# Attention edge pass: the block-to-block carry of the softmax state handed from the Vector engine to GpSimd, with a new semaphore and its call sites in the block loop and the tail

A Trainium2 kernel in raw Bass, reviewed for correctness before it was run.

## The reference

~~~python
import numpy as np
import jax
import jax.numpy as jnp
def _softmax(x, axis=-1):
    return jax.nn.softmax(x, axis=axis)
def _gelu(x):
    return jax.nn.gelu(x, approximate=True)
def _silu(x):
    return jax.nn.silu(x)
def _sigmoid(x):
    return jax.nn.sigmoid(x)
def _layernorm(x, axis=-1, eps=1e-05):
    m = jnp.mean(x, axis=axis, keepdims=True)
    v = jnp.var(x, axis=axis, keepdims=True)
    return (x - m) / jnp.sqrt(v + eps)
def _scatter_add(tgt, idx, src, axis=0):
    return tgt.at[idx].add(src)
def _segment_sum(src, seg, n):
    return jax.ops.segment_sum(src, seg, n)
kernel_name = 'mk_gnn_preln_d4_gnn_r32_810f37'
def setup_inputs(seed: int=0):
    np.random.seed(seed)
    _w = jnp.asarray
    def _rec_inputs():
        import jax
        import jax.numpy as jnp
        _gk = jax.random.key(seed)
        x = -0.0009044 + 1 * jax.random.normal(jax.random.fold_in(_gk, 1), (3125, 16), jnp.float32)
        _s = jax.random.randint(jax.random.fold_in(_gk, 2), (50000,), 0, 3125, jnp.int32)
        _d = jax.random.randint(jax.random.fold_in(_gk, 3), (50000,), 0, 3125, jnp.int32)
        _loop = jnp.arange(3125, dtype=jnp.int32)
        src = jnp.concatenate([_s, _d, _loop])
        dst = jnp.concatenate([_d, _s, _loop])
        _o = jnp.argsort(dst, stable=True)
        src = src[_o]
        dst = dst[_o]
        edge_attr_16 = -3.57403e-05 + 0.999761 * jax.random.normal(jax.random.fold_in(_gk, 12), (103125, 16), jnp.float32)
        return (x, src, dst, edge_attr_16)
    x, src, dst, edge_attr_16 = _rec_inputs()
    def _L0_gnn_setup():
        import jax, jax.numpy as jnp
        import numpy as np
        N_NODES = 3125
        N_EDGES = 100000
        FEAT = 16
        HID = 64
        key = jax.random.key(seed)
        ks = jax.random.split(key, 8)
        x = jax.random.normal(ks[0], (N_NODES, FEAT), dtype=jnp.float32)
        edge_index = jax.random.randint(ks[1], (2, N_EDGES), 0, N_NODES, dtype=jnp.int64)
        W1 = jax.random.normal(ks[2], (FEAT, HID), dtype=jnp.float32) * (1.0 / np.sqrt(FEAT))
        b1 = jax.random.normal(ks[3], (HID,), dtype=jnp.float32) * 0.01
        W2 = jax.random.normal(ks[4], (HID, HID), dtype=jnp.float32) * (1.0 / np.sqrt(HID))
        b2 = jax.random.normal(ks[5], (HID,), dtype=jnp.float32) * 0.01
        W3 = jax.random.normal(ks[6], (HID, FEAT), dtype=jnp.float32) * (1.0 / np.sqrt(HID))
        b3 = jax.random.normal(ks[7], (FEAT,), dtype=jnp.float32) * 0.01
        return {'x': x, 'edge_index': edge_index, 'W1': W1, 'b1': b1, 'W2': W2, 'b2': b2, 'W3': W3, 'b3': b3}
    _L0_gnn_all = _L0_gnn_setup()
    _L0_gnn_in = {k: v for k, v in _L0_gnn_all.items() if k in ('W1', 'b1', 'W2', 'b2', 'W3', 'b3')}
    del _L0_gnn_all
    def _L1_gnn_setup():
        import jax, jax.numpy as jnp
        import numpy as np
        N_NODES = 50000
        N_EDGES = 25000
        F_IN = 16
        F_OUT = 16
        HID = 256
        def _glorot(key, shape):
            fan_in, fan_out = (shape[0], shape[1])
            lim = np.sqrt(6.0 / (fan_in + fan_out)).astype(np.float32)
            return jax.random.uniform(key, shape, jnp.float32, -lim, lim)
        key = jax.random.key(seed)
        ks = jax.random.split(key, 12)
        x = jax.random.normal(ks[0], (N_NODES, F_IN), jnp.float32)
        edge_index = jax.random.randint(ks[1], (2, N_EDGES), 0, N_NODES, jnp.int64 if jax.config.jax_enable_x64 else jnp.int32)
        return {'x': x, 'edge_index': edge_index, 'pre_w1': _glorot(ks[2], (F_IN, HID)), 'pre_b1': jnp.zeros((HID,), jnp.float32), 'pre_w2': _glorot(ks[3], (HID, HID)), 'pre_b2': jnp.zeros((HID,), jnp.float32), 'conv_w': _glorot(ks[4], (HID, HID)), 'conv_b': jnp.zeros((HID,), jnp.float32), 'post_w1': _glorot(ks[5], (2 * HID, HID)), 'post_b1': jnp.zeros((HID,), jnp.float32), 'post_w2': _glorot(ks[6], (HID, F_OUT)), 'post_b2': jnp.zeros((F_OUT,), jnp.float32)}
    _L1_gnn_all = _L1_gnn_setup()
    _L1_gnn_in = {k: v for k, v in _L1_gnn_all.items() if k in ('pre_w1', 'pre_b1', 'pre_w2', 'pre_b2', 'conv_w', 'conv_b', 'post_w1', 'post_b1', 'post_w2', 'post_b2')}
    del _L1_gnn_all
    def _L2_gnn_setup():
        import jax, jax.numpy as jnp
        import numpy as np
        N_NODES = 3125
        key = jax.random.key(seed)
        k1, k2, k3 = jax.random.split(key, 3)
        features = jax.random.normal(k1, (N_NODES, 16), dtype=jnp.float32)
        src = jax.random.randint(k2, (156250,), 0, N_NODES, dtype=jnp.int64)
        dst = jax.random.randint(k3, (156250,), 0, N_NODES, dtype=jnp.int64)
        return {'features': features, 'src': src, 'dst': dst}
    _L2_gnn_all = _L2_gnn_setup()
    _L2_gnn_in = {k: v for k, v in _L2_gnn_all.items() if k in ()}
    del _L2_gnn_all
    def _L3_gnn_setup():
        import jax, jax.numpy as jnp
        import numpy as np
        N_NODES = 30000
        N_EDGES = 9375
        IN_FEATS = 16
        OUT_FEATS = 16
        EDGE_DIM = 16
        key = jax.random.key(seed)
        ks = jax.random.split(key, 8)
        feat = jax.random.normal(ks[0], (N_NODES, IN_FEATS), dtype=jnp.float32)
        efeat = jax.random.normal(ks[1], (N_EDGES, EDGE_DIM), dtype=jnp.float32)
        W_msg = jax.random.normal(ks[2], (EDGE_DIM, IN_FEATS * OUT_FEATS), dtype=jnp.float32) * 0.1
        b_msg = jnp.zeros((IN_FEATS * OUT_FEATS,), dtype=jnp.float32)
        W_attn = jax.random.normal(ks[3], (EDGE_DIM, IN_FEATS * OUT_FEATS), dtype=jnp.float32) * 0.1
        b_attn = jnp.zeros((IN_FEATS * OUT_FEATS,), dtype=jnp.float32)
        src = jax.random.randint(ks[4], (N_EDGES,), 0, N_NODES, dtype=jnp.int32)
        dst = jax.random.randint(ks[5], (N_EDGES,), 0, N_NODES, dtype=jnp.int32)
        return {'feat': feat, 'efeat': efeat, 'W_msg': W_msg, 'b_msg': b_msg, 'W_attn': W_attn, 'b_attn': b_attn, 'src': src, 'dst': dst}
    _L3_gnn_all = _L3_gnn_setup()
    _L3_gnn_in = {k: v for k, v in _L3_gnn_all.items() if k in ('W_msg', 'b_msg', 'W_attn', 'b_attn')}
    del _L3_gnn_all
    return {'x': x, 'src': src, 'dst': dst, 'edge_attr_16': edge_attr_16, 'L0_gnn_W1': _L0_gnn_in['W1'], 'L0_gnn_b1': _L0_gnn_in['b1'], 'L0_gnn_W2': _L0_gnn_in['W2'], 'L0_gnn_b2': _L0_gnn_in['b2'], 'L0_gnn_W3': _L0_gnn_in['W3'], 'L0_gnn_b3': _L0_gnn_in['b3'], 'L1_gnn_pre_w1': _L1_gnn_in['pre_w1'], 'L1_gnn_pre_b1': _L1_gnn_in['pre_b1'], 'L1_gnn_pre_w2': _L1_gnn_in['pre_w2'], 'L1_gnn_pre_b2': _L1_gnn_in['pre_b2'], 'L1_gnn_conv_w': _L1_gnn_in['conv_w'], 'L1_gnn_conv_b': _L1_gnn_in['conv_b'], 'L1_gnn_post_w1': _L1_gnn_in['post_w1'], 'L1_gnn_post_b1': _L1_gnn_in['post_b1'], 'L1_gnn_post_w2': _L1_gnn_in['post_w2'], 'L1_gnn_post_b2': _L1_gnn_in['post_b2'], 'L3_gnn_W_msg': _L3_gnn_in['W_msg'], 'L3_gnn_b_msg': _L3_gnn_in['b_msg'], 'L3_gnn_W_attn': _L3_gnn_in['W_attn'], 'L3_gnn_b_attn': _L3_gnn_in['b_attn']}
def reference(x, src, dst, edge_attr_16, L0_gnn_W1, L0_gnn_b1, L0_gnn_W2, L0_gnn_b2, L0_gnn_W3, L0_gnn_b3, L1_gnn_pre_w1, L1_gnn_pre_b1, L1_gnn_pre_w2, L1_gnn_pre_b2, L1_gnn_conv_w, L1_gnn_conv_b, L1_gnn_post_w1, L1_gnn_post_b1, L1_gnn_post_w2, L1_gnn_post_b2, L3_gnn_W_msg, L3_gnn_b_msg, L3_gnn_W_attn, L3_gnn_b_attn):
    import jax
    import jax.numpy as jnp
    def _L0_gnn_ref(x, edge_index, W1, b1, W2, b2, W3, b3):
        import jax, jax.numpy as jnp
        import numpy as np
        N_NODES = 3125
        N_EDGES = 100000
        FEAT = 16
        HID = 64
        N = x.shape[0]
        loops = jnp.arange(N, dtype=edge_index.dtype)
        row = jnp.concatenate([edge_index[0], loops])
        col = jnp.concatenate([edge_index[1], loops])
        deg = jax.ops.segment_sum(jnp.ones_like(col, dtype=x.dtype), col, num_segments=N)
        deg_inv_sqrt = jnp.where(deg > 0, jax.lax.rsqrt(jnp.maximum(deg, 1e-12)), 0.0)
        norm = deg_inv_sqrt[row] * deg_inv_sqrt[col]
        def gcn_layer(h, W, b):
            h = h @ W
            msg = norm[:, None] * h[row]
            agg = jax.ops.segment_sum(msg, col, num_segments=N)
            return agg + b
        h = jax.nn.relu(gcn_layer(x, W1, b1))
        h = jax.nn.relu(gcn_layer(h, W2, b2))
        return gcn_layer(h, W3, b3)
    def _L1_gnn_ref(x, edge_index, pre_w1, pre_b1, pre_w2, pre_b2, conv_w, conv_b, post_w1, post_b1, post_w2, post_b2):
        import jax, jax.numpy as jnp
        import numpy as np
        N_NODES = 50000
        N_EDGES = 25000
        F_IN = 16
        F_OUT = 16
        HID = 256
        def _glorot(key, shape):
            fan_in, fan_out = (shape[0], shape[1])
            lim = np.sqrt(6.0 / (fan_in + fan_out)).astype(np.float32)
            return jax.random.uniform(key, shape, jnp.float32, -lim, lim)
        h = jax.nn.relu(x @ pre_w1 + pre_b1) @ pre_w2 + pre_b2
        src, dst = (edge_index[0], edge_index[1])
        msg = jax.nn.relu(h[src] @ conv_w + conv_b)
        agg = jax.ops.segment_sum(msg, dst, num_segments=h.shape[0])
        h = jnp.concatenate([h, agg], axis=-1)
        out = jax.nn.relu(h @ post_w1 + post_b1) @ post_w2 + post_b2
        return jnp.tanh(out)
    def _L2_gnn_ref(features, src, dst):
        import jax, jax.numpy as jnp
        import numpy as np
        N_NODES = 3125
        n = features.shape[0]
        ones = jnp.ones(src.shape[0], dtype=features.dtype)
        out_deg = jnp.zeros(n, dtype=features.dtype).at[src].add(ones)
        out_deg = jnp.clip(out_deg, 1.0, None)
        in_deg = jnp.zeros(n, dtype=features.dtype).at[dst].add(ones)
        in_deg = jnp.clip(in_deg, 1.0, None)
        x = features * (out_deg ** (-0.5))[:, None]
        agg = jnp.zeros_like(features).at[dst].add(x[src])
        return agg * (in_deg ** (-0.5))[:, None]
    def _L3_gnn_ref(feat, efeat, W_msg, b_msg, W_attn, b_attn, src, dst):
        import jax, jax.numpy as jnp
        import numpy as np
        N_NODES = 30000
        N_EDGES = 9375
        IN_FEATS = 16
        OUT_FEATS = 16
        EDGE_DIM = 16
        N, in_f = feat.shape
        E = efeat.shape[0]
        w_m = (efeat @ W_msg + b_msg).reshape(E, in_f, -1)
        w_a = (efeat @ W_attn + b_attn).reshape(E, in_f, -1)
        h_src = feat[src][:, :, None]
        e1 = w_m * h_src
        e2 = w_a * h_src
        seg_max = jax.ops.segment_max(e2, dst, num_segments=N)
        ex = jnp.exp(e2 - seg_max[dst])
        denom = jax.ops.segment_sum(ex, dst, num_segments=N)
        attn = ex / denom[dst]
        ft = jax.ops.segment_sum(e1 * attn, dst, num_segments=N)
        return ft.sum(axis=1)
    edge_index = jnp.stack([src, dst])
    h = jnp.maximum(_layernorm(x, axis=-1), 0.0)
    x = x + _L0_gnn_ref(h, edge_index, L0_gnn_W1, L0_gnn_b1, L0_gnn_W2, L0_gnn_b2, L0_gnn_W3, L0_gnn_b3)
    h = jnp.maximum(_layernorm(x, axis=-1), 0.0)
    x = x + _L1_gnn_ref(h, edge_index, L1_gnn_pre_w1, L1_gnn_pre_b1, L1_gnn_pre_w2, L1_gnn_pre_b2, L1_gnn_conv_w, L1_gnn_conv_b, L1_gnn_post_w1, L1_gnn_post_b1, L1_gnn_post_w2, L1_gnn_post_b2)
    h = jnp.maximum(_layernorm(x, axis=-1), 0.0)
    x = x + _L2_gnn_ref(h, src, dst)
    h = jnp.maximum(_layernorm(x, axis=-1), 0.0)
    x = x + _L3_gnn_ref(h, edge_attr_16, L3_gnn_W_msg, L3_gnn_b_msg, L3_gnn_W_attn, L3_gnn_b_attn, src, dst)
    return x
_drawn_inputs = setup_inputs
def setup_inputs(seed=0):
    import zlib
    import numpy as np
    out = dict(_drawn_inputs(seed))
    spreads = {'L1_gnn_pre_b1': (0.0, 0.1),
     'L1_gnn_pre_b2': (0.0, 0.1),
     'L1_gnn_conv_b': (0.0, 0.1),
     'L1_gnn_post_b1': (0.0, 0.464),
     'L1_gnn_post_b2': (0.0, 0.8),
     'L3_gnn_b_msg': (0.0, 0.1),
     'L3_gnn_b_attn': (0.0, 0.677)}
    factors = {'L0_gnn_b1': 8.0, 'L0_gnn_b2': 8.0, 'L0_gnn_b3': 7.469}
    for name, (base, spread) in spreads.items():
        noise = np.random.default_rng([zlib.crc32(name.encode()), seed]).standard_normal(out[name].shape)
        drawn = base * np.exp(spread * noise) if base else spread * noise
        out[name] = jnp.asarray(drawn.astype(out[name].dtype))
    for name, factor in factors.items():
        out[name] = (out[name] * factor).astype(out[name].dtype)
    return out
~~~

## The kernel before

This version passed the check below.

Parts that the change does not touch are left out, as marked.

~~~python
from contextlib import ExitStack
import concourse.bass as bass
from concourse import mybir
F32 = mybir.dt.float32
BF16 = mybir.dt.bfloat16
I32 = mybir.dt.int32
ALU = mybir.AluOpType
ACT = mybir.ActivationFunctionType
X = mybir.AxisListType.X
P = 128
NODES = 3125
EDGES = 103125
F = 16
TILES = -(-NODES // P)
NPAD = TILES * P
EPAD = -(-EDGES // P) * P
HID0 = 64
HID1 = 256
LN_EPS = 1e-5
W = 16
STRIPS = -(-(NODES + 1) // W)
COLS = STRIPS * W
GROUP = 2 * P
GROUPS = EPAD // GROUP
PAIRS = GROUPS + STRIPS - 1
RUNS = 2
HOTS = 5
BODY = 8 * HOTS
CELLS = 4 * HOTS
TURNS = -(-PAIRS // BODY)
RUN = TURNS * BODY // RUNS
PAIR_TILES = -(-TURNS * BODY // P)
QW = TILES * W
HALFQ = QW // 2
BANKS = 8
CHUNKS = 7
CW = COLS // CHUNKS
SLOTS = 4
GSTEPS = -(-(EPAD + (SLOTS - 1) * (NODES + 1)) // (SLOTS * P))
GTOTAL = GSTEPS * P
BG = 5
BLK = BG * SLOTS
BLOCKS = GSTEPS // BG
TURN = 4
TURNS_IN_CHUNK = 4
CH = F * F
ROW = 3 * CH
KE = 2 * F
SPARE = NPAD - 1
GORDER = 2 * CHUNKS * TURNS_IN_CHUNK * TURN
BIG = 1e30
FETCH0 = GORDER // TURN // 2 - 5
FAR = 1 << 20
# ... lines 54 to 56 left out
class Line:
# ... lines 58 to 65 left out
    def wait_all(self):
        self.eng.wait_ge(self.sem, self.n)
def bc(ap, axis, n):
    shape = list(ap.shape)
    shape.insert(axis, n)
    return ap.unsqueeze(axis).broadcast_to(shape)
def program(nc, io, out):
    with ExitStack() as ctx:
        def sem(name):
            return ctx.enter_context(nc.semaphore(name))
        def dram(name, shape, dt):
            return nc.dram_tensor(name, shape, dt, kind="Internal").ap()
        keep = {
            "last_row": ctx.enter_context(nc.sbuf_tensor("last_row", [P, TILES], I32)),
            "x": ctx.enter_context(nc.sbuf_tensor("x_sb", [P, TILES, F], F32)),
            "ident": ctx.enter_context(nc.sbuf_tensor("ident", [P, P], F32)),
            "ones": ctx.enter_context(nc.sbuf_tensor("ones", [P, P], F32)),
            "src": ctx.enter_context(nc.sbuf_tensor("src_order", [P, GORDER, SLOTS], mybir.dt.int16)),
# ... lines 84 to 97 left out
        with ExitStack() as graph:
            keep["edges"] = graph.enter_context(nc.sbuf_tensor("edges", [P, TILES, COLS + W], BF16))
            keep["deg"] = graph.enter_context(nc.sbuf_tensor("deg", [P, 3, TILES], F32))
            keep["indeg"] = graph.enter_context(nc.sbuf_tensor("indeg", [P, TILES], F32))
            keep["missing"] = graph.enter_context(nc.sbuf_tensor("missing", [P, GORDER, SLOTS], BF16))
            build_edges(nc, io, keep, d, sem)
            degrees(nc, io, keep, d, sem)
            with nc.sbuf_tensor("start", [P, GORDER], I32) as keep["start"]:
# ... lines 106 to 114 left out
def build_edges(nc, io, keep, d, sem):
    ident, ones, edges = keep["ident"], keep["ones"], keep["edges"]
    with ExitStack() as ctx:
        def sb(name, shape, dt=F32):
            return ctx.enter_context(nc.sbuf_tensor(name, shape, dt))
# ... lines 120 to 128 left out
        with ExitStack() as prep:
            def tb(name, shape, dt=F32):
                return prep.enter_context(nc.sbuf_tensor(name, shape, dt))
# ... lines 132 to 152 left out
            cuts = prep.enter_context(nc.psum_tensor("cuts", [P, GROUPS], F32))
            tr = prep.enter_context(nc.psum_tensor("tr", [P, PAIR_TILES, 4, P], F32))
            with nc.Block() as block:
# ... lines 156 to 187 left out
                def _(pe):
# ... lines 189 to 193 left out
                    for k in range(PAIR_TILES):
                        for s in range(2):
                            nc.tensor.transpose(tr[:, k, s, :], t1[:, k, s * P:(s + 1) * P], ident[:, :])
                            last = nc.tensor.transpose(tr[:, k, 2 + s, :], t2[:, k, s * P:(s + 1) * P], ident[:, :])
                        last.then_inc(b_pe, 1)
                @block.vector
                def _(dve):
# ... lines 201 to 263 left out
        acc = ctx.enter_context(nc.psum_tensor("acc", [P, BANKS, 512], F32))
# ... lines 265 to 314 left out
def degrees(nc, io, keep, d, sem):
    ident, ones, edges, deg, indeg = (keep[n] for n in ("ident", "ones", "edges", "deg", "indeg"))
    with ExitStack() as ctx:
        def sb(name, shape, dt=F32):
            return ctx.enter_context(nc.sbuf_tensor(name, shape, dt))
# ... lines 320 to 322 left out
        sums = ctx.enter_context(nc.psum_tensor("sums", [P, CHUNKS, 512], F32))
        turned = ctx.enter_context(nc.psum_tensor("turned", [P, TILES], F32))
# ... lines 325 to 361 left out
class Fetch:
    PAIRS = GORDER // TURN // 2
    def __init__(self, nc, ctx, io, keep, d, sem):
        self.nc, self.edge_rows, self.start, self.edges_order = nc, io["edge_rows"], keep["start"], d["edges_order"]
        self.ix = [ctx.enter_context(nc.sbuf_tensor(f"ix{v}", [P, TURN], I32)) for v in range(2)]
        self.got = [ctx.enter_context(nc.sbuf_tensor(f"got{v}", [P, TURN, SLOTS * KE], F32)) for v in range(2)]
# ... lines 368 to 380 left out
    def gather_again(self, pool, i, v):
        pool.wait_ge(self.gathered[v], i * (16 * TURN))
        pool.wait_ge(self.stored[v], i * 16)
        self.gather(pool, i, v)
    def store(self, sp, i, v):
        sp.wait_ge(self.gathered[v], i * (16 * TURN) + 16 * TURN)
        sp.dma_start(self.edges_order[bass.ds(i * (2 * P) + v * P, P), :],
                     self.got[v][:, :, :].rearrange("p g n -> p (g n)")).then_inc(self.stored[v], 16)
    def wait_stored(self, sp, pairs):
        for v in range(2):
            sp.wait_ge(self.stored[v], 16 * pairs)
def edge_groups(nc, io, keep, d, sem):
    ones, indeg, start, missing = keep["ones"], keep["indeg"], keep["start"], keep["missing"]
    with ExitStack() as ctx:
        def sb(name, shape, dt=F32):
            return ctx.enter_context(nc.sbuf_tensor(name, shape, dt))
# ... lines 397 to 411 left out
        small = ctx.enter_context(nc.psum_tensor("q_small", [P, 2, TILES], F32))
        hist = ctx.enter_context(nc.psum_tensor("q_hist", [P, 2, GSTEPS], F32))
        offs = ctx.enter_context(nc.psum_tensor("q_offs", [P, 2], F32))
# ... lines 415 to 537 left out
def layer0(nc, io, keep, d, sem, fetch):
    ident, ones, edges, deg, x = (keep[n] for n in ("ident", "ones", "edges", "deg", "x"))
    dis = deg[:, 0, :]
    with ExitStack() as ctx:
        def sb(name, shape, dt=F32):
            return ctx.enter_context(nc.sbuf_tensor(name, shape, dt))
# ... lines 544 to 554 left out
        acc = ctx.enter_context(nc.psum_tensor("acc0", [P, CHUNKS, 512], F32))
        small = ctx.enter_context(nc.psum_tensor("small0", [P, 512], F32))
# ... lines 557 to 560 left out
        with nc.Block() as block:
# ... lines 562 to 637 left out
            def _(dve):
# ... lines 639 to 664 left out
                for g, tiles in enumerate(G3):
# ... lines 666 to 671 left out
                    nc.vector.tensor_tensor(h[:, a:e, :], small[:, 0:(e - a) * F].rearrange("p (t f) -> p t f", f=F),
                                            bc(dis[:, a:e], 2, F), ALU.mult).then_inc(c_used, 1)
                dve.wait_ge(c_used, 2 * len(G1) + 2 * len(G3))
                v.add(nc.vector.memset(parts[:, :, 3 * F:2 * P], 0.0))
# ... lines 676 to 683 left out
def layer1_nodes(nc, io, keep, d, sem, fetch):
    ident, edges, x = keep["ident"], keep["edges"], keep["x"]
    PART = 5
    PN = PART * P
    HALF = PN // 2
    ROUNDS = TILES // PART
    with ExitStack() as ctx:
        def sb(name, shape, dt=F32):
            return ctx.enter_context(nc.sbuf_tensor(name, shape, dt))
# ... lines 693 to 698 left out
        low = ctx.enter_context(nc.psum_tensor("low1", [P, 4, 512], F32))
        high = ctx.enter_context(nc.psum_tensor("high1", [P, 4, 512], F32))
# ... lines 701 to 816 left out
def layer1_sum(nc, io, keep, d, sem):
    edges, deg, ident = keep["edges"], keep["deg"], keep["ident"]
    src_order, missing = keep["src"], keep["missing"]
    SCOLS = COLS // (2 * CHUNKS * TURNS_IN_CHUNK)
    with ExitStack() as ctx:
        def sb(name, shape, dt=F32):
            return ctx.enter_context(nc.sbuf_tensor(name, shape, dt))
# ... lines 824 to 828 left out
        acc = ctx.enter_context(nc.psum_tensor("acc1", [P, CHUNKS, 512], F32))
        tr = ctx.enter_context(nc.psum_tensor("tr1", [SLOTS * KE, TURN, P], F32))
# ... lines 831 to 841 left out
        with nc.Block() as block:
# ... lines 843 to 898 left out
            def _(act):
# ... lines 900 to 909 left out
                for f in range(2):
                    def whole(j):
                        chunk(j)
                        nc.scalar.copy(stage[:, :], acc[:, bass.ds(j - f * CHUNKS, 1), 0:CW]).then_inc(m_evac, 1)
                    chunks(act, f, whole)
                act.wait_ge(m_raw, 1)
# ... lines 916 to 943 left out
def layer1_post(nc, io, keep, d, sem):
    ident, x = keep["ident"], keep["x"]
    with ExitStack() as ctx:
        def sb(name, shape, dt=F32):
            return ctx.enter_context(nc.sbuf_tensor(name, shape, dt))
# ... lines 949 to 953 left out
        zps = ctx.enter_context(nc.psum_tensor("zps", [P, 4, 512], F32))
        ops = ctx.enter_context(nc.psum_tensor("ops", [F, 2, 512], F32))
        xps = ctx.enter_context(nc.psum_tensor("xps", [P, TILES * F], F32))
# ... lines 957 to 1021 left out
def layer2(nc, io, keep, d, sem):
    ident, ones, edges, deg, x = (keep[n] for n in ("ident", "ones", "edges", "deg", "x"))
    with ExitStack() as ctx:
        def sb(name, shape, dt=F32):
            return ctx.enter_context(nc.sbuf_tensor(name, shape, dt))
# ... lines 1027 to 1031 left out
        acc = ctx.enter_context(nc.psum_tensor("acc2", [P, CHUNKS, 512], F32))
        small = ctx.enter_context(nc.psum_tensor("small2", [P, TILES * F], F32))
        r_sel, r_dve, r_sq, r_sqd, r_parts, r_agg, r_evac, r_small, r_h, r_st, r_blank = (
            sem("r_" + s) for s in "sel dve sq sqd parts agg evac small h st blank".split())
        with nc.Block() as block:
# ... lines 1037 to 1063 left out
            def _(act):
                for n in range(2):
                    act.wait_ge(r_sq, n + 1)
                    nc.scalar.activation(mean[:, :], mean[:, :], ACT.Sqrt).then_inc(r_sqd, 1)
                    if n == 0:
                        for c in range(CHUNKS):
                            act.wait_ge(r_agg, c + 1)
                            nc.scalar.copy(agg[:, c * CW:(c + 1) * CW], acc[0:3 * F, c, 0:CW]).then_inc(r_evac, 1)
            @block.vector
            def _(dve):
# ... lines 1074 to 1076 left out
                layer_norm(dve, v, x, h, mean, cen, r_sq, r_sqd, 1)
                v.then(nc.vector.tensor_tensor(h[:, :, :], h[:, :, :], bc(deg[:, 1, :], 2, F), ALU.mult))
                split3(dve, v, h[:, :, :], cen[:, :, :], [parts[:, :, a * F:(a + 1) * F] for a in range(3)])
                nc.vector.tensor_copy(mean[:, :], deg[:, 1, :]).then_inc(r_parts, 1)
                dve.wait_ge(r_small, 1)
                v.then(nc.vector.tensor_tensor(h[:, :, :], small[:, :].rearrange("p (t f) -> p t f", f=F),
                                               bc(deg[:, 2, :], 2, F), ALU.mult))
                v.then(nc.vector.tensor_tensor(x[:, :, :], x[:, :, :], h[:, :, :], ALU.add))
                layer_norm(dve, v, x, h, mean, cen, r_sq, r_sqd, 2)
                nc.vector.tensor_copy(cen[:, :, :], h[:, :, :]).then_inc(r_h, 1)
class Steps:
    def __init__(self, eng, sem):
        self.eng, self.sem, self.n = eng, sem, 0
    def add(self, ins):
        ins.then_inc(self.sem, 1)
        self.n += 1
        return self.n
    def wait(self, n):
        self.eng.wait_ge(self.sem, n)
    def then(self, ins):
        self.wait(self.add(ins))
    def restart(self):
        self.wait(self.n)
        self.eng.sem_clear(self.sem)
        self.n = 0
def attention(nc, io, keep, d, sem, out):
    ident, ones, x = keep["ident"], keep["ones"], keep["x"]
    with ExitStack() as ctx:
        def sb(name, shape, dt=F32, c=ctx):
            return c.enter_context(nc.sbuf_tensor(name, shape, dt))
# ... lines 1107 to 1114 left out
def attention_masks(nc, keep, d, sem, marks, merge_row, head_row, flags):
    with ExitStack() as ctx:
        def sb(name, shape, dt=F32):
            return ctx.enter_context(nc.sbuf_tensor(name, shape, dt))
# ... lines 1119 to 1124 left out
        with nc.Block() as block:
# ... lines 1126 to 1135 left out
            def _(dve):
# ... lines 1137 to 1145 left out
                v.then(nc.vector.tensor_copy(marks[:, :, 1], same[:, :]))
                first, last = ids[:, 1, 0:1], ids[:, 1, GSTEPS - 1:GSTEPS]
                v.then(nc.vector.tensor_tensor(s[:, 0:1], first, last, ALU.is_equal))
                v.then(nc.vector.tensor_tensor(whole, s[:, 0:1], going, ALU.mult))
                v.then(nc.vector.tensor_scalar(t1[:, :], this, first, None, ALU.is_equal))
# ... lines 1151 to 1159 left out
def attention_edges(nc, io, keep, d, sem, marks, lastrow):
    src, ident = keep["src"], keep["ident"]
    VOPS = [(0, 4), (8, 12), (16, 20)]
    EARLY, LATE1, LATE3 = (4, 5, 6), (7,), (12, 13, 14, 15)
    BYACT = [*EARLY, *LATE1, *LATE3]
    ORDER = [4, 5, 0, 1, 2, 3, 6, 7, 8, 9, 10, 11, 12, 16, 17, 18, 19, 13, 14, 15]
    NV, NS = len(VOPS), len(BYACT)
    VBANKS = 4
    BYPE = 4
    SUM_READ = (3, 4, 6, 7)
    SUM_DONE = (2, 2, 3, 4)
    NM = 2
    assert BG == 5 and SLOTS == 4 and sorted(ORDER) == list(range(BLK))
    with ExitStack() as ctx:
        def sb(name, shape, dt=F32):
            return ctx.enter_context(nc.sbuf_tensor(name, shape, dt))
        KM = F + 2
        w = sb("w_edge", [P, 2 * CH])
        ef = [sb(f"ef{u}", [P, BG * P]) for u in range(2)]
        hs = [sb(f"hs{u}", [P, BLK, F]) for u in range(2)]
        gix = [sb(f"gix{u}", [P, BLK], I32) for u in range(2)]
        mk = [sb(f"mk{u}", [P, BG, NM]) for u in range(2)]
        e = [sb(f"e{u}", [P, BLK, 2 * CH]) for u in range(2)]
        states = [sb(f"states{u}", [P, BG, 2 * CH]) for u in range(2)]
        shifts = [sb(f"shifts{u}", [P, BG, CH]) for u in range(2)]
        scale = [sb(f"scale{u}", [P, CH]) for u in range(2)]
        pairs = sb("pairs", [P, BG, 2 * F, F])
        wps = ctx.enter_context(nc.psum_tensor("wps", [P, VBANKS + 2, 2 * CH], F32))
        sums = ctx.enter_context(nc.psum_tensor("slot_sums", [P, 2, 2 * CH], F32))
        a_w, a_mult, a_read_v, a_read_s, a_sub, a_exp, a_weighed, a_sum, a_halved, a_acc, a_shift, a_last, a_step, a_go = (
            sem("a_" + s) for s in "w mult read_v read_s sub exp weighed sum halved acc shift last step go".split())
        a_gix = [sem("a_gix0"), sem("a_gix1")]
        a_ef = [sem("a_ef0"), sem("a_ef1")]
        a_gather = [sem("a_gather0"), sem("a_gather1")]
        a_kept = [sem("a_kept0"), sem("a_kept1")]
        a_stored = [sem("a_stored0"), sem("a_stored1")]
        GM = 16 * BLK
        shifts_t = d["rows_shift"].rearrange("(p j) c -> p j c", p=P)
        states_t = d["rows_state"][0:GTOTAL, :].rearrange("(p j) c -> p j c", p=P)
        ef_t = d["ef_order"].rearrange("k g p -> k (g p)")
        src_t = src[:, :, :].rearrange("p g c -> p (g c)")
        def all_e2(u, g0, g1):
            return e[u][:, g0 * SLOTS:g1 * SLOTS, :].rearrange(
                "p (g c) (i a o) -> p g (c i) a o", c=SLOTS, a=2, o=F)[:, :, :, 0, :]
        def four(ap):
            return ap.rearrange("p (i a o) -> p i a o", a=2, o=F)
        def cols(b, n):
# ... lines 1207 to 1209 left out
        with nc.Block() as block:
            @block.sync
            def _(sp):
                for c in range(SLOTS):
                    sp.dma_start(w[c * KE:c * KE + KM, :], io["w_edge"]).then_inc(a_w, 16)
                def features(u, b):
                    sp.dma_start(ef[u][:, :], ef_t[:, cols(b, BG * P)]).then_inc(a_ef[u], 16)
                def store_shifts(u, b):
                    sp.wait_ge(a_shift, b + 1)
                    sp.dma_start(shifts_t[:, cols(b, BG), :], shifts[u][:, :, :]).then_inc(a_kept[u], 16)
                def store_states(u, b):
                    sp.wait_ge(a_acc, b * BG + 2 * BG)
                    sp.dma_start(states_t[:, cols(b, BG), :], states[u][:, :, :]).then_inc(a_stored[u], 16)
                features(0, 0)
                features(1, 1)
                sp.wait_ge(a_mult, BLK)
                features(0, 2)
                store_shifts(0, 0)
                sp.wait_ge(a_mult, 2 * BLK)
                features(1, 3)
                store_shifts(1, 1)
                store_states(0, 0)
                with sp.Fori(1, BLOCKS // 2 - 1) as i:
                    for u in range(2):
                        sp.wait_ge(a_mult, i * 2 * BLK + (u + 1) * BLK)
                        features(u, i * 2 + (2 + u))
                        store_shifts(u, i * 2 + u)
                        store_states(1 - u, i * 2 + (u - 1))
                store_shifts(0, BLOCKS - 2)
                store_states(1, BLOCKS - 3)
                store_shifts(1, BLOCKS - 1)
                store_states(0, BLOCKS - 2)
                store_states(1, BLOCKS - 1)
                for u in range(2):
                    sp.wait_ge(a_kept[u], 16 * (BLOCKS // 2))
                    sp.wait_ge(a_stored[u], 16 * (BLOCKS // 2) + 16)
            @block.gpsimd
            def _(pool):
                def gather(u, b, copies):
                    pool.wait_ge(a_gix[u], copies)
                    pool.sem_inc(a_go, 1)
                    for s in range(BLK):
                        nc.gpsimd.indirect_dma_start(
                            out=hs[u][:, s, :], out_offset=None, in_=d["h_table"],
                            in_offset=bass.IndirectOffsetOnAxis(ap=gix[u][:, s:s + 1], axis=0)).then_inc(a_gather[u], 16)
                def turn(k):
                    for u in range(2):
                        pool.wait_ge(a_gather[u], k * GM + GM)
                        pool.wait_ge(a_read_v, k * 2 * NV + NV * (u + 2))
                        pool.wait_ge(a_read_s, k * 2 * NS + NS * (u + 2))
                        gather(u, k * 2 + (u + 2), k + 2)
                gather(0, 0, 1)
                gather(1, 1, 1)
                turn(0)
                with pool.Fori(1, BLOCKS // 2 - 1) as k:
                    turn(k)
            @block.tensor
            def _(pe):
                def product(u, s, bank):
                    g, k = s // SLOTS, s % SLOTS * KE
                    nc.tensor.matmul(wps[:, bank, :], ef[u][k:k + KM, g * P:(g + 1) * P],
                                     w[k:k + KM, :], start=True, stop=True).then_inc(a_mult, 1)
                def for_dve(u, b, n, free):
                    pe.wait_ge(a_read_v, b * NV + free)
                    s0, s1 = VOPS[n]
                    for s in range(s0, s1):
                        product(u, s, s - s0)
                def for_act(u, b, slots):
                    for s in slots:
                        n = BYACT.index(s)
                        pe.wait_ge(a_read_s, b * NS + (NS + n - 1))
                        product(u, s, VBANKS + n % 2)
                def summed(u, b, g):
                    pe.wait_ge(a_weighed, b * BYPE + (g + 1))
                    pe.wait_ge(a_acc, b * BG + SUM_READ[g])
                    for c in range(SLOTS):
                        ins = nc.tensor.matmul(sums[:, g % 2, :], ident[:, :], e[u][:, g * SLOTS + c, :],
                                               start=(c == 0), stop=(c == SLOTS - 1))
                    ins.then_inc(a_sum, 1)
                def period(u, b, before):
                    def add(g):
# ... lines 1291 to 1304 left out
                    for_act(u, b, (13, 14, 15))
                pe.wait_ge(a_w, 16 * SLOTS)
                pe.wait_ge(a_ef[0], 16)
                period(0, 0, None)
                pe.wait_ge(a_ef[1], 16)
                period(1, 1, None)
                with pe.Fori(0, BLOCKS // 2 - 1) as i:
                    for u in range(2):
                        pe.wait_ge(a_ef[u], i * 16 + 32)
                        period(u, i * 2 + (2 + u), i * 2 + u)
                for u in range(2):
                    for g in (1, 0, *range(2, BYPE)):
                        summed(u, BLOCKS - 2 + u, g)
            @block.scalar
            def _(act):
                def multiply(u, b, steps):
                    for s in steps:
                        act.wait_ge(a_mult, b * BLK + made(s))
                        bank = VBANKS + BYACT.index(s) % 2
                        for f in range(F):
                            at = slice(f * 2 * F, (f + 1) * 2 * F)
                            ins = nc.scalar.mul(e[u][:, s, at], wps[:, bank, at], hs[u][:, s, f:f + 1])
                        ins.then_inc(a_read_s, 1)
                def exponentials(u, b):
                    act.wait_ge(a_sub, b * (BG + 1) + 1)
                    nc.scalar.activation(scale[u][:, :], scale[u][:, :], ACT.Exp).then_inc(a_exp, 1)
                    for n, g in enumerate(reversed(range(BG))):
                        act.wait_ge(a_sub, b * (BG + 1) + (n + 2))
                        e2 = all_e2(u, g, g + 1)[:, 0, :, :]
                        nc.scalar.activation(e2, e2, ACT.Exp).then_inc(a_exp, 1)
                act.sem_inc(a_read_s, NS)
                act.wait_ge(a_gather[0], GM)
                multiply(0, 0, BYACT)
                def turn(u, b, gathered):
                    act.wait_ge(a_gather[1 - u], gathered)
                    act.wait_ge(a_sum, b * BYPE + 1)
                    multiply(1 - u, b + 1, EARLY)
                    exponentials(u, b)
                    multiply(1 - u, b + 1, LATE1)
                    act.wait_ge(a_sum, b * BYPE + 4)
                    multiply(1 - u, b + 1, LATE3)
                with act.Fori(0, BLOCKS // 2 - 1) as i:
                    turn(0, i * 2, i * GM + GM)
                    turn(1, i * 2 + 1, i * GM + 2 * GM)
                turn(0, BLOCKS - 2, BLOCKS // 2 * GM)
                exponentials(1, BLOCKS - 1)
            @block.vector
            def _(dve):
                def multiply(u, b, n):
                    s0, s1 = VOPS[n]
                    dve.wait_ge(a_mult, b * BLK + made(s1 - 1))
                    nc.vector.tensor_tensor(
                        e[u][:, s0:s1, :].rearrange("p s (i c) -> p (s i) c", c=2 * F),
                        wps[:, 0:s1 - s0, :].rearrange("p s (i c) -> p (s i) c", c=2 * F),
                        bc(hs[u][:, s0:s1, :].rearrange("p s i -> p (s i)"), 2, 2 * F), ALU.mult
                    ).then_inc(a_read_v, 1)
                def masks(v, u, b):
                    v.add(nc.vector.tensor_copy(mk[u][:, :, :], marks[:, cols(b, BG), :]))
                def gather_index(u, b):
                    nc.vector.tensor_copy(gix[u][:, :], src_t[:, cols(b, BLK)]).then_inc(a_gix[u], 1)
                def shift(u, g):
                    return shifts[u][:, g, :].rearrange("p (i o) -> p i o", o=F)
                def largest(v, u, b, g0, g1, read):
                    dve.wait_ge(a_read_s, b * NS + (NS + read))
                    e2 = all_e2(u, g0, g1)
                    v.then(nc.vector.tensor_tensor(pairs[:, g0:g1, :, :], e2[:, :, 0:2 * F, :],
# ... lines 1371 to 1374 left out
                def up(v, u, g):
                    before = shift(u, g - 1) if g else shift(1 - u, BG - 1)
                    return v.add(nc.vector.scalar_tensor_tensor(shift(u, g), before, mk[u][:, g, 0:1], shift(u, g),
                                                                ALU.add, ALU.max))
                def down(u, g):
                    return nc.vector.scalar_tensor_tensor(
                        shift(u, g - 1), shift(u, g), mk[u][:, g, 0:1], shift(u, g - 1), ALU.add, ALU.max)
                def downs(v, u, b):
                    for g in (4, 3, 2):
                        v.then(down(u, g))
                    down(u, 1).then_inc(a_shift, 1)
                    dve.wait_ge(a_shift, b + 1)
                def subtract(u, g):
                    e2 = e[u][:, g * SLOTS:(g + 1) * SLOTS, :].rearrange("p c (i a o) -> p c i a o", a=2, o=F)[
                        :, :, :, 0, :]
                    nc.vector.tensor_tensor(e2, e2, bc(shift(u, g), 1, SLOTS), ALU.subtract).then_inc(a_sub, 1)
                def rescale(u):
                    nc.vector.scalar_tensor_tensor(
                        scale[u][:, :].rearrange("p (i o) -> p i o", o=F), shift(1 - u, BG - 1), mk[u][:, 0, 0:1],
                        shift(u, 0), ALU.add, ALU.subtract).then_inc(a_sub, 1)
                HALF = SLOTS * CH
                def group(u, g):
                    return e[u][:, g * SLOTS:(g + 1) * SLOTS, :].rearrange("p c n -> p (c n)")
                def weigh(v, u, b):
                    dve.wait_ge(a_exp, (b + 1) * (BG + 1))
                    for g in range(BG):
                        pair = e[u][:, g * SLOTS:(g + 1) * SLOTS, :].rearrange("p c (i a o) -> p (c i) a o", a=2, o=F)
                        ins = nc.vector.tensor_tensor(pair[:, :, 1, :], pair[:, :, 0, :], pair[:, :, 1, :], ALU.mult)
                        if g < BYPE:
                            ins.then_inc(a_weighed, 1)
                        else:
                            v.add(ins)
                def halve(u, g):
                    both = group(u, g)
                    return nc.vector.tensor_tensor(both[:, 0:HALF], both[:, 0:HALF], both[:, HALF:2 * HALF], ALU.add)
                def quarter(v, u, g):
                    both = group(u, g)
                    v.add(nc.vector.tensor_tensor(both[:, 0:HALF // 2], both[:, 0:HALF // 2],
                                                  both[:, HALF // 2:HALF], ALU.add))
                def carry(v, u, b, stored):
                    dve.wait_ge(a_acc, b * BG + BG)
                    dve.wait_ge(a_stored[u], stored)
                    v.add(nc.vector.tensor_tensor(
                        four(states[u][:, 0, :]), four(states[1 - u][:, BG - 1, :]),
                        bc(scale[u][:, :].rearrange("p (i o) -> p i o", o=F), 2, 2), ALU.mult))
                def accumulate(v, u, b, g):
                    if g < BYPE:
                        total = sums[:, g % 2, :]
                        dve.wait_ge(a_sum, b * BYPE + (BYPE + SUM_DONE[g]))
                    else:
                        total = e[u][:, g * SLOTS, :]
                        v.wait(v.n)
                    dve.wait_ge(a_acc, b * BG + (g + BG))
                    if g == 0:
                        ins = nc.vector.tensor_tensor(states[u][:, 0, :], states[u][:, 0, :], total, ALU.add)
                    else:
                        ins = nc.vector.scalar_tensor_tensor(states[u][:, g, :], states[u][:, g - 1, :],
                                                             mk[u][:, g, 1:2], total, ALU.mult, ALU.add)
                    ins.then_inc(a_acc, 1)
                v = Steps(dve, a_step)
                dve.sem_inc(a_acc, BG)
                dve.sem_inc(a_sum, BYPE)
                dve.sem_inc(a_halved, 1)
                for u in range(2):
                    dve.sem_inc(a_stored[u], 16)
                    gather_index(u, u)
                v.add(nc.vector.memset(states[1][:, BG - 1, :], 0.0))
                v.add(nc.vector.memset(shifts[1][:, BG - 1, :], 0.0))
                masks(v, 0, 0)
                dve.wait_ge(a_gather[0], GM)
                gather_index(0, 2)
                dve.sem_inc(a_read_v, NV)
                for n in range(NV):
                    multiply(0, 0, n)
                dve.wait_ge(a_read_v, 2 * NV)
                largest(v, 0, 0, 0, 3, len(EARLY) + len(LATE1))
                v.wait(largest(v, 0, 0, 3, BG, NS))
                for g in range(BG):
                    v.wait(up(v, 0, g))
                downs(v, 0, 0)
                rescale(0)
# ... lines 1456 to 1460 left out
                def block_step(v, u, b, i, more=True):
                    w = 1 - u
                    if not isinstance(b, int) or b < BLOCKS - 2:
                        gather_index(u, b + 2)
                    weigh(v, w, b - 1)
                    masks(v, u, b)
                    if not isinstance(i, int) or i > 0:
                        dve.wait_ge(a_kept[u], i * 16)
                    dve.wait_ge(a_read_v, b * NV + 2 * NV)
                    largest(v, u, b, 0, 3, len(EARLY) + len(LATE1))
                    found = largest(v, u, b, 3, BG, NS)
                    v.wait(found)
                    for g in range(2):
                        v.wait(up(v, u, g))
                    shifted = up(v, u, 2)
                    halve(w, 4).then_inc(a_halved, 1)
                    v.wait(shifted)
                    shifted = up(v, u, 3)
                    carry(v, w, b - 1, i * 16 + 16 * u)
                    v.wait(shifted)
                    shifted = up(v, u, 4)
                    v.wait(shifted - 1)
                    accumulate(v, w, b - 1, 0)
                    accumulate(v, w, b - 1, 1)
                    v.wait(shifted)
                    downs(v, u, b)
                    rescale(u)
                    if more:
                        dve.wait_ge(a_gather[w], (i + (1 + u)) * GM)
                    def next_block(n):
                        if more:
                            multiply(w, b + 1, n)
                    subtract(u, 4)
                    next_block(0)
# ... lines 1495 to 1497 left out
                    next_block(1)
                    dve.wait_ge(a_halved, b + 1)
                    quarter(v, w, 4)
                    accumulate(v, w, b - 1, 3)
                    accumulate(v, w, b - 1, 4)
                    dve.wait_ge(a_acc, b * BG + BG)
                    next_block(2)
                block_step(v, 1, 1, 0)
                v.restart()
                with dve.Fori(0, BLOCKS // 2 - 2) as i:
                    block_step(v, 0, i * 2 + 2, i + 1)
                    block_step(v, 1, i * 2 + 3, i + 1)
                    v.restart()
                block_step(v, 0, BLOCKS - 2, BLOCKS // 2 - 1)
                block_step(v, 1, BLOCKS - 1, BLOCKS // 2 - 1, more=False)
                weigh(v, 1, BLOCKS - 1)
                carry(v, 1, BLOCKS - 1, 16 * (BLOCKS // 2))
                v.wait(v.n)
                for g in range(BYPE, BG):
                    v.then(halve(1, g))
                    quarter(v, 1, g)
                v.wait(v.n)
                for g in range(BG):
                    accumulate(v, 1, BLOCKS - 1, g)
                dve.wait_ge(a_acc, BLOCKS * BG + BG)
                nc.vector.tensor_copy(lastrow[:, 0:2 * CH], states[1][:, BG - 1, :]).then_inc(a_last, 1)
                nc.vector.tensor_copy(lastrow[:, 2 * CH:ROW], shifts[1][:, BG - 1, :]).then_inc(a_last, 1)
                dve.wait_ge(a_last, 2)
def attention_merge(nc, keep, d, sem, merge_row, head_row, flags, lastrow):
    ident, ones = keep["ident"], keep["ones"]
    with ExitStack() as ctx:
        def sb(name, shape, dt=F32):
            return ctx.enter_context(nc.sbuf_tensor(name, shape, dt))
# ... lines 1531 to 1536 left out
        tmp = sb("mtmp", [P, 2, 4, P])
        acc = sb("macc", [P, 2, 2, P])
        joined = sb("joined", [P, 2, 2, P])
        prod = sb("mprod", [P, P])
        outrow = sb("outrow", [P, 2 * CH])
        tps = ctx.enter_context(nc.psum_tensor("tps", [P, 12, P], F32))
        mps = ctx.enter_context(nc.psum_tensor("mps", [P, 2, P], F32))
        ops = ctx.enter_context(nc.psum_tensor("mops", [P, 4, P], F32))
        j_load, j_dve, j_flat, j_tr, j_in, j_exp, j_ready, j_back, j_row, j_out = (
            sem("j_" + s) for s in "load dve flat tr in exp ready back row out".split())
        with nc.Block() as block:
            @block.gpsimd
# ... lines 1549 to 1580 left out
            def _(dve):
# ... lines 1582 to 1605 left out
                for g in range(2):
                    for k in range(2):
                        own = cols[:, 2 * (k + 1) + g, :]
                        v.then(nc.vector.tensor_tensor(own, own, tmp[:, g, 0, :], ALU.mult))
                        v.then(nc.vector.tensor_tensor_scan(acc[:, k, g, :], tmp[:, g, 1, :], own, 0.0,
                                                            ALU.mult, ALU.add))
                    first_sh = cols[:, 6 + g, :]
# ... lines 1613 to 1619 left out
                for g in range(2):
                    for k in range(2):
                        first = cols[:, 6 + 2 * (k + 1) + g, :]
                        v.then(nc.vector.tensor_tensor(prod[:, 1:P], acc[:, k, g, 0:P - 1], tmp[:, g, 3, 1:P], ALU.mult))
                        v.then(nc.vector.tensor_tensor(joined[:, k, g, :], first, tmp[:, g, 2, :], ALU.mult))
                        v.then(nc.vector.tensor_tensor(joined[:, k, g, 1:P], joined[:, k, g, 1:P], prod[:, 1:P],
# ... lines 1626 to 1631 left out
def attention_out(nc, keep, d, sem, out):
    x = keep["x"]
    PART = 5
    ROUNDS = TILES // PART
    full = NODES // P
    with ExitStack() as ctx:
        def sb(name, shape, dt=F32):
            return ctx.enter_context(nc.sbuf_tensor(name, shape, dt))
# ... lines 1640 to 1645 left out
        PER = 4
# ... lines 1647 to 1676 left out
def kernel(**inputs):
# ... lines 1678 to 1704 left out
    io = {k[3:]: nc.dram_tensor(k, v.shape, mb.dt.from_np(v.dtype), kind="ExternalInput").ap()
          for k, v in arrays.items()}
    out = nc.dram_tensor("out_0", (NODES, F), mb.dt.float32, kind="ExternalOutput").ap()
# ... lines 1708 to 1710 left out
~~~

## The change

The Vector engine is the busiest engine in the attention edge pass. The change hands it one instruction less per block: the product of the previous block's last state and the rescale factor, written to the first state row, is now issued on GpSimd between its gathers. GpSimd waits for the previous block's accumulates, for the exponential of the rescale factor and for the store of the old states. It then raises `a_carried`, which the Vector engine awaits before accumulating group 0.

~~~diff
--- before.py
+++ after.py
@@ -1185,10 +1185,10 @@
         scale = [sb(f"scale{u}", [P, CH]) for u in range(2)]
         pairs = sb("pairs", [P, BG, 2 * F, F])
         wps = ctx.enter_context(nc.psum_tensor("wps", [P, VBANKS + 2, 2 * CH], F32))
         sums = ctx.enter_context(nc.psum_tensor("slot_sums", [P, 2, 2 * CH], F32))
-        a_w, a_mult, a_read_v, a_read_s, a_sub, a_exp, a_weighed, a_sum, a_halved, a_acc, a_shift, a_last, a_step, a_go = (
-            sem("a_" + s) for s in "w mult read_v read_s sub exp weighed sum halved acc shift last step go".split())
+        a_w, a_mult, a_read_v, a_read_s, a_sub, a_exp, a_weighed, a_sum, a_halved, a_acc, a_shift, a_last, a_step, a_go, a_carried = (
+            sem("a_" + s) for s in "w mult read_v read_s sub exp weighed sum halved acc shift last step go carried".split())
         a_gix = [sem("a_gix0"), sem("a_gix1")]
         a_ef = [sem("a_ef0"), sem("a_ef1")]
         a_gather = [sem("a_gather0"), sem("a_gather1")]
         a_kept = [sem("a_kept0"), sem("a_kept1")]
@@ -1257,13 +1257,23 @@
                         pool.wait_ge(a_gather[u], k * GM + GM)
                         pool.wait_ge(a_read_v, k * 2 * NV + NV * (u + 2))
                         pool.wait_ge(a_read_s, k * 2 * NS + NS * (u + 2))
                         gather(u, k * 2 + (u + 2), k + 2)
+                        carry(u, k * 2 + u, k * 16 + 16)
+                def carry(u, b, stored):
+                    pool.wait_ge(a_acc, b * BG + BG)
+                    pool.wait_ge(a_exp, b * (BG + 1) + 1)
+                    pool.wait_ge(a_stored[u], stored)
+                    nc.gpsimd.tensor_tensor(
+                        four(states[u][:, 0, :]), four(states[1 - u][:, BG - 1, :]),
+                        bc(scale[u][:, :].rearrange("p (i o) -> p i o", o=F), 2, 2), ALU.mult).then_inc(a_carried, 1)
                 gather(0, 0, 1)
                 gather(1, 1, 1)
                 turn(0)
                 with pool.Fori(1, BLOCKS // 2 - 1) as k:
                     turn(k)
+                carry(0, BLOCKS - 2, 16 * (BLOCKS // 2))
+                carry(1, BLOCKS - 1, 16 * (BLOCKS // 2))
             @block.tensor
             def _(pe):
                 def product(u, s, bank):
                     g, k = s // SLOTS, s % SLOTS * KE
@@ -1410,14 +1420,8 @@
                 def quarter(v, u, g):
                     both = group(u, g)
                     v.add(nc.vector.tensor_tensor(both[:, 0:HALF // 2], both[:, 0:HALF // 2],
                                                   both[:, HALF // 2:HALF], ALU.add))
-                def carry(v, u, b, stored):
-                    dve.wait_ge(a_acc, b * BG + BG)
-                    dve.wait_ge(a_stored[u], stored)
-                    v.add(nc.vector.tensor_tensor(
-                        four(states[u][:, 0, :]), four(states[1 - u][:, BG - 1, :]),
-                        bc(scale[u][:, :].rearrange("p (i o) -> p i o", o=F), 2, 2), ALU.mult))
                 def accumulate(v, u, b, g):
                     if g < BYPE:
                         total = sums[:, g % 2, :]
                         dve.wait_ge(a_sum, b * BYPE + (BYPE + SUM_DONE[g]))
@@ -1425,8 +1429,9 @@
                         total = e[u][:, g * SLOTS, :]
                         v.wait(v.n)
                     dve.wait_ge(a_acc, b * BG + (g + BG))
                     if g == 0:
+                        dve.wait_ge(a_carried, b + 1)
                         ins = nc.vector.tensor_tensor(states[u][:, 0, :], states[u][:, 0, :], total, ALU.add)
                     else:
                         ins = nc.vector.scalar_tensor_tensor(states[u][:, g, :], states[u][:, g - 1, :],
                                                              mk[u][:, g, 1:2], total, ALU.mult, ALU.add)
@@ -1475,9 +1480,8 @@
                     shifted = up(v, u, 2)
                     halve(w, 4).then_inc(a_halved, 1)
                     v.wait(shifted)
                     shifted = up(v, u, 3)
-                    carry(v, w, b - 1, i * 16 + 16 * u)
                     v.wait(shifted)
                     shifted = up(v, u, 4)
                     v.wait(shifted - 1)
                     accumulate(v, w, b - 1, 0)
@@ -1510,10 +1514,8 @@
                     v.restart()
                 block_step(v, 0, BLOCKS - 2, BLOCKS // 2 - 1)
                 block_step(v, 1, BLOCKS - 1, BLOCKS // 2 - 1, more=False)
                 weigh(v, 1, BLOCKS - 1)
-                carry(v, 1, BLOCKS - 1, 16 * (BLOCKS // 2))
-                v.wait(v.n)
                 for g in range(BYPE, BG):
                     v.then(halve(1, g))
                     quarter(v, 1, g)
                 v.wait(v.n)
~~~

## The check

The check is the build for the chip, then a run in the instruction-level simulator with its race detector on. The run must end, and the outputs must be finite and agree with the reference within bounds. The ways it can end:

A. it passes
B. a data race: two accesses to the same memory (SBUF, PSUM or DRAM) that nothing orders, a PSUM bank conflict among them
C. a semaphore race: a wait that different increments can meet, or an increment or clear that is not ordered with a wait and can change what the wait sees
D. deadlock or hang: instructions wait on each other for ever, whether the build finds the cycle, the simulator stops, or the run times out
E. NaN or inf turns up in an output or on the way
F. wrong values: finite, but they differ from the reference by more than the check allows
G. a read of memory that was never written or still holds another tile's data, or an access out of bounds
H. the build refuses the kernel: no space, an operand or instruction that the hardware rules do not allow, or a check of the builder such as low-precision accumulation
I. the chip stops the program with an error

## The review, before the run

Sizes used: `EPAD` = 103168, `GSTEPS` = 220, `BLOCKS` = 44, `BG` = 5, `BYPE` = 4, `NV` = 3, `NS` = 8, `GM` = 320.

**Counts.** `turn(0)` and the loop over k = 1..20 carry blocks 0..41, and the two calls after the loop carry 42 and 43. That makes 44 increments of `a_carried`. `accumulate(..., b, 0)` waits for `b + 1`, with a largest wait of 44. The old store threshold for block 2k+u was 16(k+1). The new `k * 16 + 16` is the same, and the tail uses 16·22 as before.

**`states[u][:, 0, :]`.** GpSimd writes it after `a_stored[u]`, so the store DMA of block b-2 has finished reading. The Vector engine reads it after `a_carried`. Rows 1 to 4 inherit the store ordering through `a_carried` and then the `a_acc` chain. Safe.

**`states[1-u][:, BG-1, :]`.** The wait `a_acc >= b*BG+BG` covers all accumulates of block b-1. For block 0 the initial `dve.sem_inc(a_acc, BG)` meets that wait before the memset of `states[1]` is even issued. However, `a_exp >= 1` follows `rescale(0)`, which follows `a_step` waits that count the memset. Safe.

**`scale[u]`.** The read follows `a_exp >= b*(BG+1)+1`, and the scale exponential is the first of the six in a block. The next `rescale(u)` is two blocks later, after `accumulate` has waited for this carry. Safe.

**Deadlock.** GpSimd runs gather(c+2), carry(c), gather(c+3).
- carry(c) needs the scale exponential of block c, hence gather(c+1), and the accumulates of c-1, hence carry(c-1). Both come earlier in the queue.
- gather(c+3) waits for the multiplies of block c+1. On ScalarE these need the sums of c-1, hence carry(c-1).

No cycle was found.

**Semaphore ambiguity.** `a_carried` has one producer. Each carry follows the previous one through `a_acc`. The next store on `a_stored[u]` cannot start before the carry it would confuse.

**Operands.** All are fp32 in SBUF, with the same four-dimensional patterns as before and no PSUM. The GpSimd product is legal and gives the same values.

**`block_step` without its carry.** `v.wait(shifted - 1)` now names `up(v, u, 3)`, which was already awaited, so it is redundant. `halve(w, 4)` still follows `v.wait(found)`, which counts the last product of `weigh`. Safe.

**The tail.** This place deserves the least trust. Removing the carry there also removed the `v.wait(v.n)` behind it. What remains is `weigh(v, 1, BLOCKS - 1)` followed directly by `v.then(halve(1, g))` with g = 4.

`weigh` ends at g = 4 = `BYPE`. It takes the `else: v.add(ins)` branch, which increments `a_step` and waits for nothing. That product writes the `pair[:, :, 1, :]` halves of `e[1][:, 16:20, :]`.

`halve(1, 4)` reads columns 0:1024 and 1024:2048 of the same group and writes 0:1024. Its operands therefore include every element just written, and its output overwrites half of them. `v.then` waits only after issuing its own instruction, so no wait lies between the two. The new `a_carried` wait comes later, inside `accumulate`, and concerns `states`.

Both instructions run on the Vector engine, but that does not order the data. The Trainium skill's VectorE page says the drain between operations does not make a same-engine read-after-write safe without a semaphore. The kernel follows this elsewhere: `a_halved` is awaited between `halve` and `quarter`, `a_acc` between accumulates, and `v.wait(found)` before the loop's `halve`. The old `v.wait(v.n)` covered both the carry and the last weigh product. Only the first of those reasons moved to GpSimd.

The code is straight-line and runs once per execution, so a race detector should see an unordered write and read of `e1`. Values could still come out right in a simulator that executes in order, so the expected first failure is the race report.

Chances: A 6%, B 88%, C 1%, D 2%, E 0.5%, F 1%, G 0.5%, H 1%, I 0%.

Forecast: B.

## The result

The version failed with a data race.

~~~text
RaceCondition: Single-core race (core 0)
READ(e1) without proper synchronization with prior op WRITE(e1) which is DVE instruction #3531, but this READ is only synchronized with DVE instructions through #3526.
Prior Instruction I-8468 : DVE TensorTensor out=[dt.float32@e1_set+8208:[[10240, 128], [32, 64], [1, 16]]] in=[dt.float32@e1_set+8192:[[10240, 128], [32, 64], [1, 16]], dt.float32@e1_set+8208:[[10240, 128], [32, 64], [1, 16]]] op=AluOpType.mult  update:S[a_step]++1
Current Instruction I-8469 : DVE TensorTensor out=[dt.float32@e1_set+8192:[[10240, 128], [1, 1024]]] in=[dt.float32@e1_set+8192:[[10240, 128], [1, 1024]], dt.float32@e1_set+9216:[[10240, 128], [1, 1024]]] op=AluOpType.add  update:S[a_step]++1
~~~

## The repair

A later version passed the same check. Against the failing version:

~~~diff
--- before.py
+++ after.py
@@ -1509,18 +1509,19 @@
                 block_step(v, 1, 1, 0)
                 v.restart()
                 with dve.Fori(0, BLOCKS // 2 - 2) as i:
                     block_step(v, 0, i * 2 + 2, i + 1)
                     block_step(v, 1, i * 2 + 3, i + 1)
                     v.restart()
                 block_step(v, 0, BLOCKS - 2, BLOCKS // 2 - 1)
                 block_step(v, 1, BLOCKS - 1, BLOCKS // 2 - 1, more=False)
                 weigh(v, 1, BLOCKS - 1)
+                v.wait(v.n)
                 for g in range(BYPE, BG):
                     v.then(halve(1, g))
                     quarter(v, 1, g)
                 v.wait(v.n)
                 for g in range(BG):
                     accumulate(v, 1, BLOCKS - 1, g)
                 dve.wait_ge(a_acc, BLOCKS * BG + BG)
                 nc.vector.tensor_copy(lastrow[:, 0:2 * CH], states[1][:, BG - 1, :]).then_inc(a_last, 1)
                 nc.vector.tensor_copy(lastrow[:, 2 * CH:ROW], shifts[1][:, BG - 1, :]).then_inc(a_last, 1)
~~~

## Why

**The fault.** The change deleted two lines of the tail together:

`carry(v, 1, BLOCKS - 1, 16 * (BLOCKS // 2))`
`v.wait(v.n)`

The carry moved to GpSimd. The wait behind it covered more than the carry. `weigh(v, 1, BLOCKS - 1)` just above ends with group 4. Since `BYPE = 4`, that group fails `if g < BYPE:` and takes `v.add(ins)`, which raises `a_step` and waits for nothing. In the passing version `v.n` therefore counted this product as well as the carry, and the one wait ordered both.

After the change the next instruction is `v.then(halve(1, g))` with g = 4. `then` is `self.wait(self.add(ins))`: the wait stands behind the instruction it is given, never in front. Nothing then lies between the last weigh product and `halve`.

**The message.** A slot of `e1` is `2 * CH` = 512 elements, so group 4 (slots 16 to 19) starts at 16 · 512 = 8192.
- I-8468 writes at `e1_set+8208` with pattern `[32, 64], [1, 16]`. That is `pair[:, :, 1, :]`: 64 runs of 16 elements, starting 16 past 8192.
- I-8469 reads 1024 elements at 8192 and 1024 at 9216. These are the two halves of the group, since `HALF = SLOTS * CH` = 1024. Each input holds 32 of the 64 runs just written. The output at 8192 also overwrites 32 of them.
- I-8469 updates `a_step`. The loop's call is `halve(w, 4).then_inc(a_halved, 1)`, so the report can only be the tail call.

The report says that the read is ordered only through #3526, while the write is #3531. If the detector numbers Vector instructions consecutively, the five products of `weigh` are #3527 to #3531. #3526 is then the last accumulate of block 42, which `dve.wait_ge(a_acc, b * BG + BG)` at the end of `block_step` covers. The numbering is inferred, but it fits: every product of this `weigh` is unawaited.

**Why the loop is clean.** In `block_step` the call to `weigh` is followed by `masks`, `largest` and `v.wait(found)`. The count `found` is later than the weigh product's, so that wait covers it before `halve(w, 4)`. Removing the carry there took away no wait that `halve` needed.

**The repair.** It is one line, `v.wait(v.n)` between `weigh` and the loop over `halve`. At that point `v.n` includes the group 4 product, so the Vector engine waits for the product's completion increment before `halve` is issued. This orders the read after the write, and the overlapping write as well. It is a real ordering on the semaphore that the producer raises, so it cures the fault and does not merely silence the report.

The later `v.wait(v.n)`, the `accumulate` calls and the copies to `lastrow` are context in that diff and have no part in it. The GpSimd `carry`, its waits and `a_carried` were not changed. With them in place the repaired version passed, so handing the product to GpSimd was not the cause.

**Not settled.** The failing run stopped at the report, so it does not show whether the values would have been right. The repaired code is what the change would have been with the tail wait kept, so the run that passed covers that case.

## On a chip

It could do harm: the Trainium skill's VectorE page reports stale reads measured on trn2 between two consecutive Vector instructions with no semaphore, and says the drain does not prevent them. Here `halve` reaches the last-written elements only at the end of its second input, so the exposure may be small; no chip run of this kernel is shown. A stale read would put unweighted message values into the last group's sum of the last block.

## The review in hindsight

The review was right in letter, place and pair of instructions. The deciding step was to ask what else the deleted `v.wait(v.n)` had counted: "The old `v.wait(v.n)` covered both the carry and the last weigh product. Only the first of those reasons moved to GpSimd."

Two readings supported it. `weigh` at g = 4 falls into `v.add(ins)` because `BYPE` is 4, and `then` waits only behind its own instruction. It also separated the tail from the loop, where `v.wait(found)` protects `halve(w, 4)`; the report's `a_step` update confirms the tail. Its column ranges, 0:1024 and 1024:2048, match the offsets 8192 and 9216.

The long trace of GpSimd's waits, counts and gather order found nothing, and the repaired version passed with that part unchanged.

## What to carry to other kernels

When an instruction moves to another engine and the wait behind it is deleted too, list every increment that the wait's count included, not only the moved instruction's. A wait on a running total such as `v.wait(v.n)` often orders earlier Vector instructions as well, and each of them that no earlier wait covers needs another wait or an explicit drain before its data is read or overwritten in the same Block. Check the straight-line tail apart from the loop body, because the same call can be protected in one and bare in the other. Program order on the Vector engine is no substitute for that wait.
